# A change to a kernel

A Trainium2 kernel in Tile for eight cores. Each change is traced through the code before it is run; then its result is given, and at the end why.

## The inputs

From the reference program:

~~~python
kernel_name = 'mk_adj_preln_d2_adj_r2_d24bcc'
_drawn_inputs = setup_float32
def setup_float32(seed: int=0):
    np.random.seed(seed)
    _w = jnp.asarray
    def _rec_inputs():
        import jax
        import jax.numpy as jnp
        _gk = jax.random.key(0)
        x = -0.000929 + 1 * jax.random.normal(jax.random.fold_in(_gk, 1), (8192, 64), jnp.float32)
        _a = jax.random.bernoulli(jax.random.fold_in(_gk, 2), 0.000976562, (8192, 8192))
        _a = jnp.logical_or(_a, jnp.eye(8192, dtype=bool))
        _af = _a.astype(jnp.float32)
        _af = _af * jax.random.uniform(jax.random.fold_in(_gk, 3), (8192, 8192), jnp.float32, 0.05, 1)
        adj = _af
        return (x, adj)
    x, adj = _rec_inputs()
    def _L0_gnn_setup():
        import jax, jax.numpy as jnp
        import numpy as np
        P_DROP = 0.1
        key = jax.random.key(0)
        k1, k2, k3 = jax.random.split(key, 3)
        N, D = (8192, 64)
        x = jax.random.normal(k1, (N, D), dtype=jnp.float32)
        adj = jax.random.uniform(k2, (N, N), dtype=jnp.float32)
        u = jax.random.uniform(k3, (N, D), dtype=jnp.float32)
        return {'x': x, 'adj': adj, 'u': u}
    _L0_gnn_all = _L0_gnn_setup()
    _L0_gnn_in = {k: v for k, v in _L0_gnn_all.items() if k in ('u',)}
    del _L0_gnn_all
    def _L1_gnn_setup():
        import jax, jax.numpy as jnp
        import numpy as np
        HOP = 2
        N = 8192
        HIDDEN = 64
        key = jax.random.key(0)
        k1, k2, k3 = jax.random.split(key, 3)
        user_embs = jax.random.normal(k1, (N, HIDDEN), dtype=jnp.float32)
        adj = jax.random.uniform(k2, (N, N), dtype=jnp.float32)
        limit = float(np.sqrt(6.0 / (2 * HIDDEN + HIDDEN)))
        W = jax.random.uniform(k3, (HOP, 2 * HIDDEN, HIDDEN), dtype=jnp.float32, minval=-limit, maxval=limit)
        return {'user_embs': user_embs, 'adj': adj, 'W': W}
    _L1_gnn_all = _L1_gnn_setup()
    _L1_gnn_in = {k: v for k, v in _L1_gnn_all.items() if k in ('W',)}
    del _L1_gnn_all
    return {'x': x, 'adj': adj, 'L0_gnn_u': _L0_gnn_in['u'], 'L1_gnn_W': _L1_gnn_in['W']}
def setup_float32(seed=0):
    import zlib
    import numpy as np
    out = dict(_drawn_inputs(seed))
    spreads = {}
    factors = {}
    for name, (base, spread) in spreads.items():
        noise = np.random.default_rng([zlib.crc32(name.encode()), seed]).standard_normal(out[name].shape)
        drawn = base * np.exp(spread * noise) if base else spread * noise
        out[name] = jnp.asarray(drawn.astype(out[name].dtype))
    for name, factor in factors.items():
        out[name] = (out[name] * factor).astype(out[name].dtype)
    return out
def setup_inputs():
    return {k: jnp.asarray(v).astype(jnp.bfloat16) for k, v in setup_float32(0).items()}
~~~

## The kernel

This version passes the check below.

~~~python
import concourse.bass as bass
from concourse import mybir
from concourse.masks import make_identity
BF = mybir.dt.bfloat16
F32 = mybir.dt.float32
ALU = mybir.AluOpType
ACTF = mybir.ActivationFunctionType
AXX = mybir.AxisListType.X
EPS = 1e-05
NB = 8
def colbase(v):
    return 512 * (v % 2) + 128 * (v // 2)
def input_shard_spec():
    rows = (("core_a", "core_b", "hbm"), None)
    return {"x": rows, "adj": rows, "L0_gnn_u": rows}
def kernel(tc, ins, outs):
    nc = tc.nc
    x, adj, u, W = ins["x"], ins["adj"], ins["L0_gnn_u"], ins["L1_gnn_W"]
    out = outs[0]
    groups = [list(range(8))]
    adj_v = adj.rearrange("(g x v) (c a j) -> v g a x c j", v=NB, x=32, a=4, c=8)
    adj_c = adj.rearrange("(g x v) (c a j) -> v c a x g j", v=NB, x=32, a=4, c=8)
    with (
        tc.sbuf_pool(name="sb", bufs=1) as sb,
        tc.sbuf_pool(name="ld", bufs=5) as ld,
        tc.sbuf_pool(name="wk", bufs=2) as wk,
        tc.psum_pool(name="ps", bufs=1) as ps,
    ):
        xin = sb.tile([128, NB, 64], BF, name="xin")
        uin = sb.tile([128, NB, 64], BF, name="uin")
        eps = sb.tile([128, 1], F32, name="eps")
        warm = sb.tile([128, 1], F32, name="warm")
        wall = sb.tile([128, 4, 128], BF, name="wall")
        w1s = sb.tile([128, 64], BF, name="w1s")
        w1a, w1b, w2a, w2b = (wall[:, k, :] for k in range(4))
        ident = sb.tile([128, 128], BF, name="ident")
        aT = sb.tile([128, 32, 1024], F32, name="aT")
        aTb = aT[:].bitcast(BF).rearrange("p w (i q) -> p w i q", q=2)
        h0mine = sb.tile([128, NB, 64], BF, name="h0mine")
        h1mine = sb.tile([128, NB, 64], BF, name="h1mine")
        g2mine = sb.tile([128, NB, 64], BF, name="g2mine")
        fin = sb.tile([128, NB, 64], BF, name="fin")
        x1 = sb.tile([128, NB, 64], F32, name="x1")
        th = sb.tile([128, NB, 64], F32, name="th")
        h0 = sb.tile([128, 8, NB, 64], BF, name="h0")
        h1 = [sb.tile([128, 8, 64], BF, name=f"h1_{v}") for v in range(NB)]
        g2 = [sb.tile([128, 8, 2, 64], BF, name=f"g2_{k}") for k in range(4)]
        res = [sb.tile([128, 8, 4, 64], BF, name=f"res_{k}") for k in range(2)]
        h1T = sb.tile([128, 4, 128], BF, name="h1T")
        h2T = sb.tile([128, 4, 128], BF, name="h2T")
        shared = [h0[:]] + [t[:] for t in h1] + [t[:] for t in g2] + [t[:] for t in res]
        with tc.collective(replica_groups=groups, shared_outs=shared, sems=19) as cc, tc.manual_schedule():
            def gather(k, dst, src, acquire):
                inc = cc.remote_dma_broadcast_einops(dst, src, remote_sem=cc.sems[k], repeat="R p f -> S p R f")
                cc.wait_inc(cc.sems[k], inc, acquire=[acquire])
            def rows(v, g, nc_):
                t = ld.tile([128, 2048], BF, name="t")
                for a in range(4):
                    nc.sync.dma_start(
                        out=t[32 * a:32 * a + 32, :256 * nc_].rearrange("p (c j) -> p c j", c=nc_), in_=adj_v[v, g, a][:, :nc_]
                    )
                c0 = colbase(v) + 32 * g
                nc.vector.transpose(
                    out=aT[:, :4 * nc_, c0:c0 + 32].rearrange("p (c b) i -> p c b i", b=4),
                    in_=t[:, :256 * nc_].bitcast(F32).rearrange("p (c y b) -> p c b y", c=nc_, b=4),
                )
            def cols(v, c, eng):
                t = ld.tile([128, 4, 256], BF, name="u", bufs=2)
                for a in range(4):
                    eng.dma_start(out=t[32 * a:32 * a + 32], in_=adj_c[v, c, a])
                return t
            def flip(t, v, c):
                nc.vector.transpose(
                    out=aT[:, 4 * c:4 * c + 4, colbase(v):colbase(v) + 128].rearrange("p b (g x) -> p g b x", x=32),
                    in_=t[:].bitcast(F32).rearrange("p g (y b) -> p g b y", b=4),
                )
            nc.vector.memset(wall[:], 0.0)
            Wv = W.rearrange("k (s r) d -> r (k s) d", s=2)
            for k in range(2):
                lo = slice(64 * k, 64 * k + 64)
                nc.gpsimd.dma_start(out=wall[lo, :, lo], in_=Wv)
            nc.sync.dma_start(out=xin[:], in_=x.rearrange("(p v) d -> p v d", v=NB))
            nc.sync.dma_start(out=uin[:], in_=u.rearrange("(p v) d -> p v d", v=NB))
            nc.vector.memset(eps[:], EPS)
            nc.scalar.activation(out=warm[:], in_=eps[:], func=ACTF.Sqrt)
            s1 = sb.tile([128, NB], F32, name="s1")
            s2 = sb.tile([128, NB], F32, name="s2")
            xc = sb.tile([128, NB, 64], F32, name="xc")
            sq = sb.tile([128, NB, 64], F32, name="sq")
            keep = sb.tile([128, NB, 64], F32, name="keep")
            nc.vector.tensor_reduce(out=s1[:], in_=xin[:], axis=AXX, op=ALU.add)
            nc.vector.tensor_scalar(out=s1[:], in0=s1[:], scalar1=1.0 / 64, scalar2=None, op0=ALU.mult)
            nc.vector.tensor_tensor(out=xc[:], in0=xin[:], in1=s1[:].unsqueeze(2).broadcast_to([128, NB, 64]), op=ALU.subtract)
            nc.scalar.activation(out=sq[:], in_=xc[:], func=ACTF.Square)
            nc.vector.tensor_scalar(out=keep[:], in0=uin[:], scalar1=0.1, scalar2=1.0 / (1.0 - 0.1), op0=ALU.is_ge, op1=ALU.mult)
            nc.vector.tensor_reduce(out=s2[:], in_=sq[:], axis=AXX, op=ALU.add)
            nc.scalar.activation(out=s2[:], in_=s2[:], func=ACTF.Sqrt, bias=eps[:], scale=1.0 / 64)
            nc.vector.scalar_tensor_tensor(out=keep[:], in0=xc[:], scalar=0.0, in1=keep[:], op0=ALU.max, op1=ALU.mult)
            nc.vector.reciprocal(out=s2[:], in_=s2[:])
            nc.vector.tensor_tensor(out=h0mine[:], in0=keep[:], in1=s2[:].unsqueeze(2).broadcast_to([128, NB, 64]), op=ALU.mult)
            make_identity(nc, ident[:])
            gather(0, h0[:].rearrange("p c v d -> p c (v d)"), h0mine[:].rearrange("p v d -> p (v d)"), h0[:])
            agg = [[ps.tile([128, 256], F32, name=f"agg{k}{h}") for h in range(2)] for k in range(2)]
            agg_open = set()
            done = set()
            def hop1(vis, vj, last=False):
                for k in range(2):
                    for h in range(2):
                        vv = sorted(v // 2 for v in vis if v % 2 == k and v // 4 == h)
                        if not vv:
                            continue
                        lo, hi = vv[0], vv[-1] + 1
                        assert hi - lo == len(vv)
                        for c in range(8):
                            col = c % 2
                            nc.tensor.matmul(
                                agg[k][h][64 * col:64 * col + 64, 128 * (lo - 2 * h):128 * (hi - 2 * h)],
                                h1[vj][:, c, :], aTb[:, 4 * c + vj // 2, 512 * k + 128 * lo:512 * k + 128 * hi, vj % 2],
                                start=(k, h, col) not in agg_open, stop=last and c >= 6,
                                tile_position=(0, 64 * col), skip_group_check=True,
                            )
                            agg_open.add((k, h, col))
                for vi in vis:
                    assert (vi, vj) not in done
                    done.add((vi, vj))
            def hop1g(v, vj, g0, g1, cs=range(8)):
                k, h = v % 2, v // 4
                r0, r1 = colbase(v) + 32 * g0, colbase(v) + 32 * g1
                off = 512 * k + 256 * h
                for c in cs:
                    col = c % 2
                    nc.tensor.matmul(
                        agg[k][h][64 * col:64 * col + 64, r0 - off:r1 - off], h1[vj][:, c, :], aTb[:, 4 * c + vj // 2, r0:r1, vj % 2],
                        start=False, stop=False, tile_position=(0, 64 * col), skip_group_check=True,
                    )
            aggS = [[sb.tile([128, 256], BF, name=f"aggS{k}{h}") for h in range(2)] for k in range(2)]
            def close(h):
                nc.vector.tensor_copy(out=aggS[0][h][:], in_=agg[0][h][:])
                nc.scalar.copy(out=aggS[1][h][:], in_=agg[1][h][:])
            ys = {}
            def hop0(v, c):
                if c == 0:
                    ys[v] = ps.tile([128, 64], F32, name="y", bufs=2)
                    nc.tensor.matmul(ys[v][:], ident[:], xin[:, v, :], start=True, stop=False)
                for s in range(NB):
                    nc.tensor.matmul(
                        ys[v][:], aTb[:, 4 * c + s // 2, colbase(v):colbase(v) + 128, s % 2], h0[:, c, s, :],
                        start=False, stop=(c == 7 and s == 7),
                    )
            def norm(v):
                y = ys[v]
                st = wk.tile([128, 6], F32, name="st")
                mv = wk.tile([128, 2], F32, name="mv")
                sd = wk.tile([128, 1], F32, name="sd")
                z = wk.tile([128, 64], F32, name="z")
                nc.vector.bn_stats(out=st[:], in_=y[:])
                nc.vector.bn_aggr(out=mv[:], in_=st[:])
                nc.scalar.activation(out=sd[:], in_=mv[:, 1:2], func=ACTF.Sqrt, bias=eps[:])
                nc.vector.tensor_scalar(out=z[:], in0=y[:], scalar1=mv[:, 0:1], scalar2=0.0, op0=ALU.subtract, op1=ALU.max)
                nc.vector.reciprocal(out=sd[:], in_=sd[:])
                nc.vector.tensor_scalar(out=h1mine[:, v, :], in0=z[:], scalar1=sd[:], scalar2=None, op0=ALU.mult)
                gather(1 + v, h1[v][:], h1mine[:, v, :], h1[v][:])
                nc.scalar.copy(out=x1[:, v, :], in_=y[:])
            def flip_h1(vv, eng):
                tp = ps.tile([128, 128], BF, name="y", bufs=2)
                nc.tensor.transpose(tp[:], h1mine[:, 2 * vv:2 * vv + 2, :].rearrange("p k d -> p (k d)"), ident[:])
                eng(out=h1T[:, vv, :], in_=tp[:])
            for v in range(NB):
                if v == 1:
                    for k in range(2):
                        lo = slice(64 * k, 64 * k + 64)
                        nc.scalar.copy(out=w1s[lo, :], in_=wall[lo, 0, lo])
                split = v == 7
                if split:
                    u6 = cols(7, 6, nc.gpsimd)
                for g in range(4):
                    rows(v, g, 6 if split else 8)
                    if g == 1 and v > 0:
                        norm(v - 1)
                    if v == 6 and g == 1:
                        for vj in range(5):
                            hop1g(6, vj, 0, 2)
                        hop1([0, 2], 5)
                if split:
                    u7 = cols(7, 7, nc.sync)
                    flip(u6, 7, 6)
                    flip(u7, 7, 7)
                    for vj in range(6):
                        hop1g(7, vj, 0, 2, range(6))
                    hop1([0, 2], 6)
                    hop1([1, 3], 6)
                    close(0)
                for c in range(8):
                    hop0(v, c)
                if v % 2 == 0 and v > 0:
                    flip_h1(v // 2 - 1, nc.scalar.copy)
                if 0 < v < 6:
                    for vj in range(v - 1):
                        hop1([v], vj)
                    hop1(list(range(v + 1)), v - 1)
                if v == 6:
                    for vj in range(5):
                        hop1g(6, vj, 2, 4)
                        done.add((6, vj))
                    hop1([1, 3], 5)
                    hop1([4, 5, 6], 5)
            aggLS = sb.tile([128, 4, 128], BF, name="aggLS")
            pre = ps.tile([128, 4, 128], F32, name="pre")
            gp = ps.tile([128, 4, 128], F32, name="gp")
            def bulk(h):
                for k in range(2):
                    nc.tensor.matmul(pre[64 * k:64 * k + 64, 2 * h:2 * h + 2, :].rearrange("p v t -> p (v t)"), w1s[:], aggS[k][h][:],
                                     start=h == 0, stop=False, tile_position=(0, 64 * k), skip_group_check=True)
                nc.tensor.matmul(pre[:, 2 * h:2 * h + 2, :].rearrange("p v t -> p (v t)"), w1b, h1T[:, 2 * h:2 * h + 2, :].rearrange("p v t -> p (v t)"),
                                 start=False, stop=False, skip_group_check=True)
            als = {}
            def last(p, cs=range(8)):
                if 0 in cs:
                    als[p] = ps.tile([128, 128], F32, name="y", bufs=2)
                for c in cs:
                    for k in range(2):
                        nc.tensor.matmul(
                            als[p][64 * k:64 * k + 64, :], h1[7][:, c, :], aTb[:, 4 * c + 3, 512 * k + 128 * p:512 * k + 128 * p + 128, 1],
                            start=c == 0, stop=c == 7, tile_position=(0, 64 * k), skip_group_check=True,
                        )
                if 7 in cs:
                    nc.vector.tensor_copy(out=aggLS[:, p, :], in_=als[p][:])
            def hidden(p):
                nc.tensor.matmul(pre[:, p, :], w1a, aggLS[:, p, :], start=False, stop=True, skip_group_check=True)
                nc.scalar.activation(out=h2T[:, p, :], in_=pre[:, p, :], func=ACTF.Tanh)
            def spread(p):
                nc.tensor.matmul(gp[:, p, :], h2T[:, p, :], w2a, start=True, stop=True, skip_group_check=True)
                nc.vector.tensor_copy(out=g2mine[:, 2 * p:2 * p + 2, :].rearrange("p v d -> p (v d)"), in_=gp[:, p, :])
                if p == 0:
                    for q in range(2):
                        gather(9 + 9 * q, g2[0][:, :, q, :], g2mine[:, q, :], g2[0][:, :, q, :])
                    return
                gather(9 + p, g2[p][:].rearrange("p c v d -> p c (v d)"),
                       g2mine[:, 2 * p:2 * p + 2, :].rearrange("p v d -> p (v d)"), g2[p][:])
            norm(7)
            nc.scalar.activation(out=warm[:], in_=eps[:], func=ACTF.Tanh)
            hop1([4, 5, 6], 6)
            bulk(0)
            for vj in range(6):
                hop1g(7, vj, 0, 2, range(6, 8))
                hop1g(7, vj, 2, 4)
                done.add((7, vj))
            hop1([7], 6)
            close(1)
            flip_h1(3, nc.vector.tensor_copy)
            last(0)
            bulk(1)
            hidden(0)
            last(1, range(4))
            spread(0)
            last(1, range(4, 8))
            last(2)
            hidden(1)
            last(3)
            spread(1)
            hidden(2)
            o = [ps.tile([128, 2, 64], F32, name=f"agg{k}{h}") for h in range(2) for k in range(2)]
            o6 = ps.tile([128, 2, 64], F32, name="y", bufs=2)
            oat = [o[v // 2][:, v % 2, :] for v in range(NB)]
            oat[6] = o6[:, 0, :]
            def hop2w(vv):
                nc.tensor.matmul(o[vv][:].rearrange("p k d -> p (k d)"), h2T[:, vv, :], w2b, start=True, stop=False, skip_group_check=True)
                if vv == 3:
                    nc.tensor.matmul(oat[6], h2T[:, vv, :], w2b[:, 0:64], start=True, stop=False, skip_group_check=True)
            def hop2(v, piece, last):
                for q in range(2):
                    for c in range(8):
                        nc.tensor.matmul(
                            oat[v], aTb[:, 4 * c + piece, colbase(v):colbase(v) + 128, q], g2[piece][:, c, q, :],
                            start=False, stop=last and c == 7 and q == 1, skip_group_check=True,
                        )
            def finish(v0, n, sem):
                sl = slice(v0, v0 + n)
                oo = o[v0 // 2][:] if n == 2 else oat[v0].unsqueeze(1)
                nc.scalar.activation(out=th[:, sl, :], in_=oo, func=ACTF.Tanh)
                nc.vector.tensor_tensor(out=fin[:, sl, :], in0=th[:, sl, :], in1=x1[:, sl, :], op=ALU.add)
                dst = res[v0 // 4][:, :, v0 % 4:v0 % 4 + n, :]
                gather(sem, dst.rearrange("p c v d -> p c (v d)"), fin[:, sl, :].rearrange("p v d -> p (v d)"), dst)
            ov = out.rearrange("(c p h w) d -> h p c (w d)", c=8, h=2, w=4)
            for v in range(NB):
                if v % 2 == 0:
                    hop2w(v // 2)
                hop2(v, 0, False)
                if v == 0:
                    hidden(3)
                    spread(2)
                if v == 1:
                    spread(3)
            for v in range(NB):
                for piece in range(1, 4):
                    hop2(v, piece, piece == 3)
                if v in (1, 3, 5):
                    finish(v - 1, 2, 13 + v // 2)
                if v > 5:
                    finish(v, 1, 16 + v - 6)
                if v in (3, 7):
                    nc.sync.dma_start(out=ov[v // 4], in_=res[v // 4][:].rearrange("p c w d -> p c (w d)"))
~~~

## The check

Each version is built for the chip and then run in the instruction-level simulator with its race detector on. The run must end, and the outputs must be finite and agree with the reference within bounds. A version can fail by a data race, a semaphore race, a deadlock, NaN or inf, wrong values, a read of memory that it has not written, or a refusal by the build. The simulator fills memory that was never written with NaN and refuses most reads of bytes that still belong to an earlier tile. Tile gives a tile its slot at its first write; tiles of one tag take their slots in the order in which the code first writes them, while other ready work may be reordered; a deadlock over slots is found when the kernel is built.

## Change 1, to the kernel above

~~~diff
--- before.py
+++ after.py
@@ -149,6 +149,21 @@
                     )
             def norm(v):
                 y = ys[v]
+                sm = wk.tile([128, 1], F32, name="sm")
+                nm = wk.tile([128, 1], F32, name="nm")
+                ss = wk.tile([128, 1], F32, name="ss")
+                sd = wk.tile([128, 1], F32, name="sd")
+                z = wk.tile([128, 64], F32, name="z")
+                zz = wk.tile([128, 64], F32, name="zz")
+                nc.scalar.activation(out=x1[:, v, :], in_=y[:], func=ACTF.Copy, accum_out=sm[:])
+                nc.scalar.activation(out=nm[:], in_=sm[:], func=ACTF.Copy, scale=-1.0 / 64)
+                nc.scalar.activation(out=zz[:], in_=y[:], func=ACTF.Square, bias=nm[:], accum_out=ss[:])
+                nc.scalar.activation(out=sd[:], in_=ss[:], func=ACTF.Sqrt, bias=eps[:], scale=1.0 / 64)
+                nc.scalar.activation(out=z[:], in_=y[:], func=ACTF.Relu, bias=nm[:])
+                nc.gpsimd.tensor_scalar(out=h1mine[:, v, :], in0=z[:], scalar1=sd[:], scalar2=None, op0=ALU.divide)
+                gather(1 + v, h1[v][:], h1mine[:, v, :], h1[v][:])
+            def norm_last(v):
+                y = ys[v]
                 st = wk.tile([128, 6], F32, name="st")
                 mv = wk.tile([128, 2], F32, name="mv")
                 sd = wk.tile([128, 1], F32, name="sd")
@@ -161,6 +176,18 @@
                 nc.vector.tensor_scalar(out=h1mine[:, v, :], in0=z[:], scalar1=sd[:], scalar2=None, op0=ALU.mult)
                 gather(1 + v, h1[v][:], h1mine[:, v, :], h1[v][:])
                 nc.scalar.copy(out=x1[:, v, :], in_=y[:])
+            def halves(out, lhsT, rhs, **kw):
+                for k in range(2):
+                    m = slice(64 * k, 64 * k + 64)
+                    nc.tensor.matmul(out[m], lhsT[:, m], rhs, tile_position=(0, 64 * k), skip_group_check=True, **kw)
+            def full(out, lhsT, rhs, **kw):
+                nc.tensor.matmul(out, lhsT, rhs, skip_group_check=True, **kw)
+            def flip_h1(vv, eng):
+                tp = ps.tile([128, 128], F32, name="y", bufs=2)
+                halves(tp[:], h1mine[:, 2 * vv:2 * vv + 2, :].rearrange("p k d -> p (k d)"), ident[:], start=True, stop=True)
+                eng(out=h1T[:, vv, :], in_=tp[:])
+            def full(out, lhsT, rhs, **kw):
+                nc.tensor.matmul(out, lhsT, rhs, skip_group_check=True, **kw)
             def flip_h1(vv, eng):
                 tp = ps.tile([128, 128], BF, name="y", bufs=2)
                 nc.tensor.transpose(tp[:], h1mine[:, 2 * vv:2 * vv + 2, :].rearrange("p k d -> p (k d)"), ident[:])
@@ -175,7 +202,7 @@
                     u6 = cols(7, 6, nc.gpsimd)
                 for g in range(4):
                     rows(v, g, 6 if split else 8)
-                    if g == 1 and v > 0:
+                    if g == 0 and v > 0:
                         norm(v - 1)
                     if v == 6 and g == 1:
                         for vj in range(5):
@@ -188,8 +215,6 @@
                     for vj in range(6):
                         hop1g(7, vj, 0, 2, range(6))
                     hop1([0, 2], 6)
-                    hop1([1, 3], 6)
-                    close(0)
                 for c in range(8):
                     hop0(v, c)
                 if v % 2 == 0 and v > 0:
@@ -211,8 +236,8 @@
                 for k in range(2):
                     nc.tensor.matmul(pre[64 * k:64 * k + 64, 2 * h:2 * h + 2, :].rearrange("p v t -> p (v t)"), w1s[:], aggS[k][h][:],
                                      start=h == 0, stop=False, tile_position=(0, 64 * k), skip_group_check=True)
-                nc.tensor.matmul(pre[:, 2 * h:2 * h + 2, :].rearrange("p v t -> p (v t)"), w1b, h1T[:, 2 * h:2 * h + 2, :].rearrange("p v t -> p (v t)"),
-                                 start=False, stop=False, skip_group_check=True)
+                halves(pre[:, 2 * h:2 * h + 2, :].rearrange("p v t -> p (v t)"), w1b,
+                       h1T[:, 2 * h:2 * h + 2, :].rearrange("p v t -> p (v t)"), start=False, stop=False)
             als = {}
             def last(p, cs=range(8)):
                 if 0 in cs:
@@ -226,10 +251,12 @@
                 if 7 in cs:
                     nc.vector.tensor_copy(out=aggLS[:, p, :], in_=als[p][:])
             def hidden(p):
-                nc.tensor.matmul(pre[:, p, :], w1a, aggLS[:, p, :], start=False, stop=True, skip_group_check=True)
+                mm = full if p == 3 else halves
+                mm(pre[:, p, :], w1a, aggLS[:, p, :], start=False, stop=True)
                 nc.scalar.activation(out=h2T[:, p, :], in_=pre[:, p, :], func=ACTF.Tanh)
             def spread(p):
-                nc.tensor.matmul(gp[:, p, :], h2T[:, p, :], w2a, start=True, stop=True, skip_group_check=True)
+                mm = full if p > 1 else halves
+                mm(gp[:, p, :], h2T[:, p, :], w2a, start=True, stop=True)
                 nc.vector.tensor_copy(out=g2mine[:, 2 * p:2 * p + 2, :].rearrange("p v d -> p (v d)"), in_=gp[:, p, :])
                 if p == 0:
                     for q in range(2):
@@ -237,7 +264,9 @@
                     return
                 gather(9 + p, g2[p][:].rearrange("p c v d -> p c (v d)"),
                        g2mine[:, 2 * p:2 * p + 2, :].rearrange("p v d -> p (v d)"), g2[p][:])
-            norm(7)
+            hop1([1, 3], 6)
+            norm_last(7)
+            close(0)
             nc.scalar.activation(out=warm[:], in_=eps[:], func=ACTF.Tanh)
             hop1([4, 5, 6], 6)
             bulk(0)
~~~

### Trace

1. The diff, hunk by hunk.
- `norm`: `bn_stats`/`bn_aggr`, two `tensor_scalar` and `reciprocal` on VectorE become five ScalarE activations and one GpSimd divide. New `wk` tags are `sm`, `nm`, `ss`, `zz`; `sd` and `z` stay. `x1[:, v]` is now written first. The gather on sem 1+v is unchanged.
- `norm_last`: the old body, with tags `st`, `mv`, `sd`, `z`.
- Helpers `halves` and `full`, and a fp32 `flip_h1` that a later bf16 `flip_h1` shadows.
- `norm(v - 1)` moves from g==1 to g==0.
- `hop1([1, 3], 6)` and `close(0)` leave the v==7 block and come after the loop, around `norm_last(7)`.
- `bulk`, `hidden`, `spread`: some full matmuls on the `pre` and `gp` banks become two 64-column matmuls.

2. Arithmetic of the new `norm`. `sm` is the sum of y over 64 columns, from the accumulator of the Copy. `nm` = -sm/64 is minus the mean. `Square` with `bias=nm[:]` gives (y-mean)^2, and its accumulator gives `ss`. `sd` = sqrt(ss/64 + eps). `z` = relu(y - mean). The divide gives z/sd. The old body computed max(y-mean, 0) times 1/sqrt(var+eps), with the population variance of `bn_aggr`. The values agree up to rounding. Does the accumulator carry an earlier `sm`? The Trainium skill states that the accumulator output adds the results along the free dim of the instruction; no line asks for carry-over, and the destination is a fresh tile.

3. Operands by engine. ScalarE reads `ys[v]` in PSUM, which is allowed, and writes fp32 or [128,1] SBUF tiles. GpSimd reads `z` and `sd`, both SBUF, and writes `h1mine[:, v, :]` in bf16 SBUF. No GpSimd operand is PSUM, so the rule that GpSimd cannot touch PSUM holds. The [P,1] scalar `sd` is fp32. Whether `ALU.divide` is accepted on that engine the Trainium skill does not say; the engine runs software kernels for this class of instruction, so a small doubt remains.

4. Are first reads all preceded by writes? `sm` is written by the Copy before `nm` reads it; `nm` before Square and Relu; `ss` before Sqrt; `z` and `sd` before the divide. All are tiles, so Tile adds waits even on the same engine, where a statistic used as the next operand would otherwise be stale. `zz` is written and never read, and its slot is freed by its own writer. `eps` was set by `memset` at the start. `x1[:, v]` is complete for v 0 to 6 through `norm` and for v=7 through `norm_last`, before `finish`.

5. Moved call, trips by hand. At v=1, `rows(1,0,8)` is issued, then `norm(0)`; `ys[0]` was closed by `hop0(0, 7)` with stop at c==7 and s==7. At v=4, `norm(3)` follows `rows(4,0,8)`, and `ys[3]` is closed. At v=6, `norm(5)` is issued at g==0, before `hop1([0, 2], 5)` at g==1 reads `h1[5]`. In the old text the same pass of g==1 called `norm` first as well. At v=7, `norm(6)` comes before `hop1([0, 2], 6)`. Each gather therefore precedes its readers in the text.

6. Could the earlier `norm` block an engine in a cycle? ScalarE now waits for `ys[v-1]`, which PE finishes in `hop0(v-1)`. That needs the `aT` columns of v-1, written by VectorE transposes already issued, and `h0`. VectorE has no instruction from `norm` any more, so rows g 0 to 3 depend only on loads and `ld` slots. GpSimd waits for `z` and `sd`; its u6 load at v==7 is issued earlier and needs no `norm`. No wait points backwards.

7. Tag `y`, two slots. The first writes run ys0, ys1, ys2, tp(0), ys3, ys4, tp(1), ys5, ys6, tp(2), ys7, tp(3), als[0] and on. ys2 needs ys0 free: the last reader is the Relu of `norm(0)` in trip 1. tp(0) needs ys1 free: `norm(1)` in trip 2 comes earlier. ys3 needs tp(0) free, read by the ScalarE copy of `flip_h1(0)` in trip 2, ahead of `hop0(3,0)`. At the end ys7 is read by `norm_last(7)`, and tp(3) comes later. The order is that of the old text. The shadowed fp32 `flip_h1` is never called, since the second `def` runs before the v loop.

8. Moved `close(0)`. It copies `agg[0][0]` and `agg[1][0]`, covering v 0 to 3. The vj=6 contributions come from `hop1([0, 2], 6)` in the loop and `hop1([1, 3], 6)` after it; the latter is still before `close(0)`. Each pair enters `done` once. `bulk(0)` reads `aggS[k][0]` after `close(0)`. `hop1([4, 5, 6], 6)` uses `agg[k][1]`, different banks. The contribution of vj=7 comes through `last(p)`, as before. The `o` tiles reuse these banks only at `hop2w`, after `bulk`.

9. `halves`: `out[m]` is partitions 0–63, then 64–127; `lhsT[:, m]` is the matching 64 columns; K stays 128, so the row tile is 0 and the column tile is 64k, equal to the output's start partition. Both use the same row tile, so the hazard of different row tiles in one bank does not arise.

10. Written bits. In `bulk(0)` the k=0 and k=1 matmuls start on separate quadrants of `pre`. The w1b halves use `start=False` over the columns just written, so they add. In `bulk(1)`, columns 256 to 511 have clear bits, so its w1s matmuls overwrite and the halves then add. `hidden(0)` adds onto columns 0–127. In `spread`, each half of `gp` starts and stops in one matmul; clearing the bits of other columns loses no data, and nothing accumulates there. `full` for p==3 or p>1 is the old matmul.

11. Space is near the limit, so bytes per partition are added, each tile rounded up to 32. `aT` 131072; xin, uin, wall 3072; eps, warm 64; w1s, ident 384; the four bf16 [8,64] tiles 4096; x1, th 4096; h0, h1, g2, res 32768; h1T, h2T 2048; s1, s2 64; xc, sq, keep 6144; aggS 2048; aggLS 1024. That is 186880. `ld`: 5×4096 + 2×2048 = 24576, giving 211456. `wk`: st, mv, sd at 32 each and z 256 is 352, twice 704, giving 212160. New: sm, nm, ss 96 and zz 256 is 352, twice 704, giving 212864. Against 208 KiB = 212992 this leaves 128 bytes. It fits on these figures, though small constants kept by the builder are not printed and could use that margin. This is an open risk.

12. PSUM: four agg banks, two `y`, `pre` and `gp` make 8, as before.

13. Weighing. Values, ordering, slots and bits all close. The riskiest new access is the GpSimd divide feeding the gather of `h1mine[:, v, :]`; the write precedes `gather(1 + v, ...)` and is tracked by Tile. A refusal by the build, through the 128-byte margin or the divide, is the main way to fail. The forecast is a pass.

Verdict before the run: it passes the check (chance of passing: 77 in 100).

### Result

The version was refused by the build.

~~~text
AssertionError: tensor_scalar on nc.gpsimd: op0=divide and op1=bypass must each be one of bypass, add, subtract, mult, max, min, is_equal, is_gt, is_ge, is_le, is_lt, the Pool engine's TENSOR_SCALAR op set (neuron-cc: NCC_IXCG966 "Instruction engine check failed (Pool)"; a bit-vector op pair is a Vector-engine-only form there, NCC_IBIR766). not_equal and the bit-vector ops run on nc.vector.tensor_scalar; divide, pow, mod and abs_max on neither engine's tensor_scalar
~~~

## Trying a fix

The build refuses a `tensor_scalar` on `nc.gpsimd` with `op0=divide` and `op1=bypass`. The printed list for the Pool engine holds `bypass` and `mult` but not `divide`, and the message bars `divide` on VectorE's `tensor_scalar` too. The only such call is the one change 1 added to `norm`, which forms `h1mine[:, v, :]` as `z` over `sd`; steps 3 and 13 left it as a doubt. The other ops of `tensor_scalar` calls, all on `nc.vector`, are `mult`, `is_ge`, `subtract` and `max`. A repair must supply 1/`sd` and a product. `nc.vector.reciprocal` on the [128, 1] tile, as `norm_last` has it, followed by a GpSimd `mult`, keeps the statistics on ScalarE and the wide product on GpSimd.

~~~diff
--- before.py
+++ after.py
@@ -161,5 +161,6 @@
                 nc.scalar.activation(out=sd[:], in_=ss[:], func=ACTF.Sqrt, bias=eps[:], scale=1.0 / 64)
                 nc.scalar.activation(out=z[:], in_=y[:], func=ACTF.Relu, bias=nm[:])
-                nc.gpsimd.tensor_scalar(out=h1mine[:, v, :], in0=z[:], scalar1=sd[:], scalar2=None, op0=ALU.divide)
+                nc.vector.reciprocal(out=sd[:], in_=sd[:])
+                nc.gpsimd.tensor_scalar(out=h1mine[:, v, :], in0=z[:], scalar1=sd[:], scalar2=None, op0=ALU.mult)
                 gather(1 + v, h1[v][:], h1mine[:, v, :], h1[v][:])
             def norm_last(v):
~~~

Both ops are accepted forms: `reciprocal` stands in `norm_last`, and `mult` with `bypass` is in the printed list. VectorE now waits in `norm(v - 1)` for ScalarE, which waits for `hop0(v - 1, 7)`; that needs only transposes issued earlier, so no cycle arises. No tile is added, so the counted total stays 212864 of 212992 bytes. The 128 spare bytes are the main risk, since the refusal may have hidden a space error. A pass is expected. Chance of passing: 79 in 100.

The patched version was refused by the build.

~~~text
ValueError: Not enough space for pool "wk" with 1.375 kb per partition, max_allocated=0 in MemoryType.SB. There was 1.34375 kb per partition left
Pool allocated at kernel.py:26
~~~

### A second try, on top of the first

The first fault is gone: the divide is no longer refused, and the space error that it hid, the open risk of step 11, now shows. Pool `wk` wants 1.375 kb, 1408 bytes per partition, and 1.34375 kb, 1376 bytes, are left: 32 too few. The code gives the same 1408: `sm`, `nm`, `ss`, `sd`, `st` and `mv` at 32 each and `z` and `zz` at 256 each make 704, times two bufs. Before change 1 the pool took 704. The 1376 left are 160 below the 1536 that step 11's figures give, so something outside its sum takes them. The line that adds most is the tile `zz`, 512 bytes over two bufs, which `Square` writes and nothing reads. A repair must free 32 bytes. `z` has the same shape and dtype and is fully rewritten by the `Relu`, so it can take the `Square` output.

~~~diff
--- before.py
+++ after.py
@@ -155,8 +155,7 @@
                 sd = wk.tile([128, 1], F32, name="sd")
                 z = wk.tile([128, 64], F32, name="z")
-                zz = wk.tile([128, 64], F32, name="zz")
                 nc.scalar.activation(out=x1[:, v, :], in_=y[:], func=ACTF.Copy, accum_out=sm[:])
                 nc.scalar.activation(out=nm[:], in_=sm[:], func=ACTF.Copy, scale=-1.0 / 64)
-                nc.scalar.activation(out=zz[:], in_=y[:], func=ACTF.Square, bias=nm[:], accum_out=ss[:])
+                nc.scalar.activation(out=z[:], in_=y[:], func=ACTF.Square, bias=nm[:], accum_out=ss[:])
                 nc.scalar.activation(out=sd[:], in_=ss[:], func=ACTF.Sqrt, bias=eps[:], scale=1.0 / 64)
                 nc.scalar.activation(out=z[:], in_=y[:], func=ACTF.Relu, bias=nm[:])
~~~

Pool `wk` falls to six tags of 32 and one of 256, 448 bytes, 896 over two bufs, against 1376 left. `Square` and `Relu` both write `z` on ScalarE in that order, tracked by Tile, and the GpSimd product reads it only after the `Relu`; `ss` comes from the accumulator and is untouched. `wk` is the last SBUF pool, so no later one can run short. What remains is a fault in the body, such as `accum_out` beside `Copy`, not yet reached. Chance of passing: 85 in 100.

The patched version passed the check.

The run confirms both patches together, not on a chip; the space patch was never tested alone. They cure both faults. Given up: VectorE is free of `norm` no longer, since `reciprocal` waits there for ScalarE's `Sqrt`. `Square` could equally have written a slice of `sq`, idle by then. "needs only transposes issued earlier" is false: `hop0` also reads `h0`, filled by the first gather, and, at c == 0, `xin` and `ident`.

## Why change 1 failed

The deciding rule comes from the first message: GpSimd's `tensor_scalar` takes a closed set of ALU ops, and divide lies outside it on VectorE's as well. The passing kernel's `norm` used `reciprocal` and a VectorE `op0=ALU.mult`, so no divide stood there.

The runs showed a second fault, which the first one hid. A pool needs its tags' padded bytes times `bufs`, and this must fit what the pools before it left. The old `wk`, with fewer tags, fitted.

The build refuses the version, so no program exists and nothing reaches a chip.

The trace in hindsight. Step 3 went wrong. It reached the line and inferred from software kernels that only "a small doubt remains". It checked the operands' memory and dtype, but that the engine runs software does not show that its `tensor_scalar` takes every op. The printed code gave a hint, though no proof: the base kernel divides nowhere, using `reciprocal` followed by a multiplication in both normalisations, so divide was a new op on a new engine. Step 13 named the divide as a main way to fail but still forecast a pass.

Step 11 went wrong too, in its end and not in its terms. Its addition is right, and it named the margin as an open risk, but it concluded that the tiles fit with 128 bytes to spare. The second message shows that they do not. A total that close to the limit called for removing `zz`, which step 4 had found "written and never read". The patched version frees that tile and passes, so the ordering, slots and PSUM bits of steps 4 to 10 raised no fault in its run.

To carry over. When a change moves arithmetic to GpSimd's `tensor_scalar`, check each ALU op against that engine's allowed set, not only the operands' memory and dtype; divide is refused there and on VectorE's `tensor_scalar` too. And when the summed tiles come within a few hundred bytes of the limit, do not count on the margin: free a scratch tile that nothing reads.
